# A change to a kernel

A Trainium2 kernel in Tile for eight cores. Each change is traced through the code before it is run; then its result is given, and at the end why.

## The inputs

From the reference program:

~~~python
kernel_name = 'mk_prb_d1_jaxref_r4_e408e8'
_drawn_inputs = setup_float32
def setup_float32(seed: int=0):
    np.random.seed(seed)
    _w = jnp.asarray
    def _L0_attn_setup():
        import jax, jax.numpy as jnp
        import numpy as np
        EPS = 0.0001
        key = jax.random.key(0)
        ks = jax.random.split(key, 8)
        B, S, D, N = (4, 1024, 256, 64)
        return {'tokens': jax.random.normal(ks[0], (B, S, D), dtype=jnp.float32), 'norm_w': jnp.ones((D,), dtype=jnp.float32), 'W_in': jax.random.normal(ks[1], (N, D), dtype=jnp.float32) * (1.0 / np.sqrt(D)), 'b_in': jax.random.normal(ks[2], (N,), dtype=jnp.float32) * 0.02, 'W_out': jax.random.normal(ks[3], (D, N), dtype=jnp.float32) * (1.0 / np.sqrt(N)), 'b_out': jax.random.normal(ks[4], (D,), dtype=jnp.float32) * 0.02, 'W_skip': jax.random.normal(ks[5], (D, D), dtype=jnp.float32) * (1.0 / np.sqrt(D)), 'b_skip': jax.random.normal(ks[6], (D,), dtype=jnp.float32) * 0.02, 'log_decay': jnp.zeros((N,), dtype=jnp.float32)}
    _L0_attn_in = _L0_attn_setup()
    def _L0_ffn_setup():
        import jax, jax.numpy as jnp
        import numpy as np
        B, S, H, I, E = (2, 1024, 256, 128, 8)
        key = jax.random.key(0)
        ks = jax.random.split(key, 5)
        scale_h = 1.0 / np.sqrt(H)
        scale_i = 1.0 / np.sqrt(I)
        return {'hidden_states': jax.random.normal(ks[0], (B, S, H), dtype=jnp.float32), 'gate_w': jax.random.normal(ks[1], (E, H), dtype=jnp.float32) * scale_h, 'w_gate': jax.random.normal(ks[2], (E, I, H), dtype=jnp.float32) * scale_h, 'w_up': jax.random.normal(ks[3], (E, I, H), dtype=jnp.float32) * scale_h, 'w_down': jax.random.normal(ks[4], (E, H, I), dtype=jnp.float32) * scale_i}
    _L0_ffn_in = _L0_ffn_setup()
    _d = {'L0_attn_tokens': _L0_attn_in['tokens'], 'L0_attn_norm_w': _L0_attn_in['norm_w'], 'L0_attn_W_in': _L0_attn_in['W_in'], 'L0_attn_b_in': _L0_attn_in['b_in'], 'L0_attn_W_out': _L0_attn_in['W_out'], 'L0_attn_b_out': _L0_attn_in['b_out'], 'L0_attn_W_skip': _L0_attn_in['W_skip'], 'L0_attn_b_skip': _L0_attn_in['b_skip'], 'L0_attn_log_decay': _L0_attn_in['log_decay'], 'L0_ffn_gate_w': _L0_ffn_in['gate_w'], 'L0_ffn_w_gate': _L0_ffn_in['w_gate'], 'L0_ffn_w_up': _L0_ffn_in['w_up'], 'L0_ffn_w_down': _L0_ffn_in['w_down']}
    _x0 = _d['L0_attn_tokens']
    _d['L0_attn_tokens'] = jax.random.normal(jax.random.fold_in(jax.random.key(0), 1), (2, 2048, 256), dtype=_x0.dtype)
    del _x0
    return _d
def setup_float32(seed=0):
    import zlib
    import numpy as np
    out = dict(_drawn_inputs(seed))
    spreads = {'L0_attn_norm_w': (1.0, 0.2), 'L0_attn_log_decay': (0.0, 0.485)}
    factors = {'L0_attn_b_in': 3.839, 'L0_attn_b_out': 7.522, 'L0_attn_b_skip': 7.031}
    for name, (base, spread) in spreads.items():
        noise = np.random.default_rng([zlib.crc32(name.encode()), seed]).standard_normal(out[name].shape)
        drawn = base * np.exp(spread * noise) if base else spread * noise
        out[name] = jnp.asarray(drawn.astype(out[name].dtype))
    for name, factor in factors.items():
        out[name] = (out[name] * factor).astype(out[name].dtype)
    return out
def setup_inputs():
    return {k: jnp.asarray(v).astype(jnp.bfloat16) for k, v in setup_float32(0).items()}
~~~

## The kernel

This version passes the check below.

~~~python
from concourse import bass, mybir
from concourse.replica_groups import get_cc_xor_peer_info
ET = mybir.EngineType
AF = mybir.ActivationFunctionType
ALU = mybir.AluOpType
AX = mybir.AxisListType
BF = mybir.dt.bfloat16
F32 = mybir.dt.float32
EIGHT = ("core_a", "core_b", "hbm")
E1, E2 = 1e-5, 1e-4
def input_shard_spec():
    return {
        "L0_attn_tokens": ("core_a", ("core_b", "hbm"), None),
        "L0_ffn_w_gate": (EIGHT, None, None),
        "L0_ffn_w_up": (EIGHT, None, None),
        "L0_ffn_w_down": (EIGHT, None, None),
    }
def kernel(tc, ins, outs):
    nc = tc.nc
    with (
        tc.sbuf_pool(name="sb", bufs=1) as sb,
        tc.sbuf_pool(name="wk", bufs=4) as wk,
        tc.psum_pool(name="pa", bufs=3) as pa,
        tc.psum_pool(name="pg", bufs=5) as pg,
        tc.manual_schedule(),
    ):
        body(tc, ins, outs, sb, wk, pa, pg)
def body(tc, ins, outs, sb, wk, pa, pg):
    nc = tc.nc
    V, A, P, T = nc.vector, nc.scalar, nc.gpsimd, nc.tensor
    out = outs[0]
    x = ins["L0_attn_tokens"]
    of = out[:, :, :].rearrange("b s d -> (b s) d").rearrange("(r p i) d -> i p r d", r=8, i=4)
    def tl(shape, dt, name):
        return sb.tile(shape, dt, name=name)
    def ps(shape, dt, name):
        return pg.tile(shape, dt, name=name, tag="g")
    Wg = tl([128, 8, 256], BF, "Wg")
    Wu = tl([128, 8, 256], BF, "Wu")
    Wd = tl([128, 8, 256], BF, "Wd")
    FA = tl([128, 128], BF, "FA")
    V.memset(FA[:], 0.0)
    every = [tl([128, 8, 256], BF, "every%d" % i) for i in range(4)]
    mo = [tl([128, 256], BF, "mo%d" % i) for i in range(4)]
    with tc.collective(
        replica_groups=[list(range(8))],
        shared_outs=[Wg[:], Wu[:], Wd[:], FA[:]] + [e[:] for e in every],
        sems=11,
    ) as cc:
        xt = tl([128, 4, 256], BF, "xt")
        xr = x[:, :, :].rearrange("b (p i) d -> p (b i) d", i=4)
        wgn = tl([128, 256], BF, "wgn")
        wun = tl([128, 256], BF, "wun")
        wdn = tl([128, 2, 128], BF, "wdn")
        gwn = tl([8, 256], BF, "gwn")
        wsn = tl([128, 2, 256], BF, "wsn")
        win = tl([64, 256], BF, "win")
        wo2 = tl([128, 2, 64], BF, "wo2")
        nw = tl([128, 2], BF, "nw")
        bin_ = tl([128, 1], BF, "bin_")
        ld = tl([128, 1], BF, "ld")
        ldr = ins["L0_attn_log_decay"][:].rearrange("(p o) -> p o", o=1)
        row = lambda n: ins[n][:].rearrange("(o p) -> o p", o=1)
        bbc = tl([128, 2, 256], BF, "bbc")
        for dst, src in (
            (xt[:, 0:2], xr[:, 0:2]),
            (xt[:, 2:4], xr[:, 2:4]),
            (wgn[:], ins["L0_ffn_w_gate"][0]),
            (gwn[:], ins["L0_ffn_gate_w"][:, :]),
            (wun[:], ins["L0_ffn_w_up"][0]),
            (wdn[:], ins["L0_ffn_w_down"][0].rearrange("(p j) i -> p j i", j=2)),
            (wsn[:], ins["L0_attn_W_skip"][:, :].rearrange("(c p) d -> p c d", p=128)),
            (win[:], ins["L0_attn_W_in"][:, :]),
            (wo2[:], ins["L0_attn_W_out"][:, :].rearrange("(c p) n -> p c n", p=128)),
            (bin_[64:128, :], ins["L0_attn_b_in"][:].rearrange("(p o) -> p o", o=1)),
            (bbc[:, 0], row("L0_attn_b_out").to_broadcast([128, 256])),
            (bbc[:, 1], row("L0_attn_b_skip").to_broadcast([128, 256])),
        ):
            nc.sync.dma_start(out=dst, in_=src)
        ones = tl([128, 512], BF, "ones")
        V.memset(ones[:], 1.0)
        one1 = tl([128, 1], F32, "one1")
        V.memset(one1[:], 1.0)
        scr = tl([128, 1], F32, "scr")
        A.activation(scr[:], one1[:], AF.Sqrt)
        ini = tl([128, 1], F32, "ini")
        V.memset(ini[0:64, :], 1.0)
        V.memset(ini[64:128, :], 0.0)
        eps = tl([128, 2], F32, "eps")
        V.memset(eps[:, 0:1], E1)
        V.memset(eps[:, 1:2], E1 * E2)
        csel = tl([64, 9], F32, "csel")
        V.memset(csel[:], 0.0)
        d0 = tl([64, 2, 4], F32, "d0")
        V.memset(d0[:], 0.0)
        wiT = tl([128, 2, 128], BF, "wiT")
        V.memset(wiT[:], 0.0)
        V.memset(bin_[0:64, :], 0.0)
        pid = V.partition_id()
        iot = tl([128, 128], F32, "iot")
        P.iota(iot[:], pattern=[[1, 128]], base=0, channel_multiplier=-1, allow_small_or_imprecise_dtypes=True)
        ident = tl([128, 128], BF, "ident")
        V.tensor_scalar(ident[:], iot[:], 0.0, None, ALU.is_equal)
        for dst, src in (
            (nw[:], ins["L0_attn_norm_w"][:].rearrange("(c p) -> p c", c=2)),
            (ld[0:64, :], ldr),
            (ld[64:128, :], ldr),
        ):
            P.dma_start(out=dst, in_=src)
        desc = tl([128, 8], F32, "desc")
        P.iota(desc[:], pattern=[[-1, 8]], base=8, channel_multiplier=0, allow_small_or_imprecise_dtypes=True)
        warm = pa.tile([128, 512], F32, name="warm", tag="a")
        for _ in range(4):
            T.matmul(warm[:], ones[:, :128], ones[:], start=True, stop=True)
        xT = tl([128, 2, 512], BF, "xT")
        mg = tl([128, 256], BF, "mg")
        mu = tl([128, 256], BF, "mu")
        md = tl([128, 256], BF, "md")
        def idle(n):
            for _ in range(n):
                T.matmul(warm[:, 0:128], ones[:, :128], ones[:, :128], start=True, stop=True)
        def trans(dst, src, i):
            for c in range(2):
                T.transpose(dst[:, c], src[:, i, c * 128 : c * 128 + 128], ident[:])
        def bcast(k, dst, src, pat="R p f -> S p R f"):
            inc = cc.remote_dma_broadcast_einops(dst, src[:], remote_sem=cc.sems[k], repeat=pat)
            cc.wait_inc(cc.sems[k], inc, acquire=[dst])
        def cols(i, n=1):
            return slice(i * 128, (i + n) * 128)
        for i in range(2):
            xp = ps([128, 2, 128], BF, "xp%d" % i)
            trans(xp, xt, i)
            A.copy(xT[:, :, cols(i)], xp[:])
        wpg = ps([128, 256], BF, "wpg")
        for c in range(2):
            T.transpose(wpg[:, cols(c)], wgn[:, cols(c)], ident[:])
        A.copy(mg[:], wpg[:])
        bcast(0, Wg[:], mg)
        xp2 = ps([128, 2, 128], BF, "xp2")
        xp3 = ps([128, 2, 128], BF, "xp3")
        trans(xp2, xt, 2)
        trans(xp3, xt, 3)
        A.copy(xT[:, :, cols(2)], xp2[:])
        gps = ps([128, 2, 8], BF, "gps")
        for c in range(2):
            T.transpose(gps[:, c], gwn[:, cols(c)], ident[:8, :8])
        wpu = ps([128, 256], BF, "wpu")
        for c in range(2):
            T.transpose(wpu[:, cols(c)], wun[:, cols(c)], ident[:])
        wpd = pa.tile([128, 256], BF, name="wpd", tag="a")
        for j in range(2):
            T.transpose(wpd[:, cols(j)], wdn[:, j], ident[:])
        st = tl([128, 4, 6], F32, "st")
        mv = tl([128, 4, 2], F32, "mv")
        gwT = tl([128, 2, 8], BF, "gwT")
        for i in range(4):
            V.bn_stats(st[:, i], xt[:, i])
        for i in range(4):
            V.bn_aggr(mv[:, i], st[:, i])
        V.tensor_copy(gwT[:], gps[:])
        V.tensor_copy(xT[:, :, cols(3)], xp3[:])
        sq = tl([128, 2, 4], F32, "sq")
        rs = tl([128, 2, 4], F32, "rs")
        A.activation(sq[:, 1], mv[:, :, 1], AF.Sqrt, scale=1.0 + E2, bias=eps[:, 1:2])
        A.activation(sq[:, 0], mv[:, :, 1], AF.Sqrt, bias=eps[:, 0:1])
        A.activation(scr[:], one1[:], AF.Silu)
        V.tensor_copy(mu[:], wpu[:])
        bcast(1, Wu[:], mu)
        G1 = ps([128, 8], F32, "G1")
        L = ps([128, 4, 8], F32, "L")
        for c in range(2):
            T.matmul(G1[:], ones[:, :128], gwT[:, c], start=(c == 0), stop=(c == 1))
        for i in range(4):
            for c in range(2):
                T.matmul(L[:, i], xT[:, c, cols(i)], gwT[:, c], start=(c == 0), stop=(c == 1))
        swp = pa.tile([128, 3, 256], BF, name="swp", tag="a")
        for c in range(2):
            for k in range(2):
                T.transpose(swp[:, c, cols(k)], wsn[:, k, cols(c)], ident[:])
        ips = ps([128, 2, 64], BF, "ips")
        for c in range(2):
            T.transpose(ips[:, c], win[:, cols(c)], ident[:64, :64])
        V.reciprocal(rs[:, 1], sq[:, 1])
        lt = tl([128, 4, 8], F32, "lt")
        V.tensor_tensor(
            lt[:],
            mv[:, :, 0].unsqueeze(2).to_broadcast([128, 4, 8]),
            G1[:].unsqueeze(1).to_broadcast([128, 4, 8]),
            ALU.mult,
        )
        x2 = tl([128, 4, 256], BF, "x2")
        x2T = tl([128, 2, 512], BF, "x2T")
        def mkx2(i):
            V.tensor_scalar(x2[:, i], xt[:, i], mv[:, i, 0:1], rs[:, 1, i : i + 1], ALU.subtract, ALU.mult)
        nms = tl([128, 4], F32, "nms")
        V.scalar_tensor_tensor(nms[:], mv[:, :, 0], -1.0, rs[:, 1], ALU.mult, ALU.mult)
        for i in (3, 2):
            P.tensor_scalar(x2[:, i], xt[:, i], rs[:, 1, i : i + 1], nms[:, i : i + 1], ALU.mult, ALU.add)
        x2p = [ps([128, 2, 128], BF, "x2p%d" % i) for i in range(2)]
        rp0 = ps([128, 128], F32, "rp0")
        x2p += [None, None]
        x2p[3] = ps([128, 2, 128], BF, "x2p3")
        x2p[2] = ps([128, 2, 128], BF, "x2p2")
        ups = ps([128, 512], F32, "ups")
        cps = ps([128, 512], F32, "cps")
        mkx2(0)
        trans(x2p[0], x2, 0)
        V.tensor_tensor(lt[:], L[:], lt[:], ALU.subtract)
        V.reciprocal(rs[:, 0], sq[:, 0])
        mx = tl([128, 4], F32, "mx")
        V.tensor_reduce(mx[:], lt[:], AX.X, ALU.max)
        rq = tl([128, 4], F32, "rq")
        nmr = tl([128, 4], F32, "nmr")
        V.scalar_tensor_tensor(rq[:], rs[:, 0], 0.5, sq[:, 1], ALU.mult, ALU.mult)
        V.tensor_tensor(wiT[:, :, 64:128], ips[:], nw[:].unsqueeze(2).to_broadcast([128, 2, 64]), ALU.mult)
        tv = tl([128, 4], F32, "tv")
        V.tensor_tensor(tv[:], mx[:], rs[:, 0], ALU.mult)
        th = tl([128, 4], F32, "th")
        A.activation(th[:], tv[:], AF.Tanh, scale=0.5)
        trans(x2p[3], x2, 3)
        eq = tl([128, 4, 8], F32, "eq")
        V.tensor_tensor(eq[:], lt[:], mx[:].unsqueeze(2).to_broadcast([128, 4, 8]), ALU.is_equal)
        P.tensor_tensor(eq[:], eq[:], desc[:].unsqueeze(1).to_broadcast([128, 4, 8]), ALU.mult)
        V.tensor_copy(x2T[:, :, cols(0)], x2p[0][:])
        for h in range(2):
            for c in range(2):
                T.transpose(swp[64 * h : 64 * h + 64, 2, cols(c)], wo2[:, c], ident[:])
        A.copy(x2T[:, :, cols(3)], x2p[3][:])
        G = tl([128, 2, 4], BF, "G")
        V.scalar_tensor_tensor(G[:, 0], th[:], 1.0, rq[:], ALU.add, ALU.mult)
        mkx2(1)
        V.tensor_reduce(G[:, 1], eq[:], AX.X, ALU.max)
        trans(x2p[2], x2, 2)
        A.copy(x2T[:, :, cols(2)], x2p[2][:])
        A.copy(md[:].rearrange("p (h j) -> p j h", j=2), wpd[:].rearrange("p (j h) -> p j h", j=2))
        bcast(2, Wd[:], md)
        nwf = tl([128, 2], F32, "nwf")
        P.tensor_copy(nwf[:], nw[:])
        def upt(i):
            for c in range(2):
                T.matmul(ups[:, cols(i)], wiT[:, c], x2T[:, c, cols(i)], start=(c == 0), stop=(c == 1))
        upt(0)
        rps = pa.tile([128, 512], F32, name="rps", tag="a")
        T.matmul(rp0[:], G[:, 0, 0:1].to_broadcast([128, 128]), ident[:], start=True, stop=True)
        for i in range(1, 4):
            T.matmul(rps[:, cols(i)], G[:, 0, i : i + 1].to_broadcast([128, 128]), ident[:], start=True, stop=True)
        upt(3)
        trans(x2p[1], x2, 1)
        for i in range(4):
            T.matmul(cps[:, cols(i)], G[:, 1, i : i + 1].to_broadcast([128, 128]), ident[:], start=True, stop=True)
        upt(2)
        cb = tl([128, 512], BF, "cb")
        dec = tl([128, 1], F32, "dec")
        A.activation(dec[:], ld[:], AF.Tanh, scale=0.5)
        A.copy(cb[:], cps[:])
        xsT = tl([128, 2, 512], BF, "xsT")
        mask = tl([128, 8, 512], BF, "mask")
        def mkxs(i):
            s = cols(i)
            V.tensor_tensor(xsT[:, :, s], x2T[:, :, s], (rps[:, s] if i else rp0[:]).unsqueeze(1).to_broadcast([128, 2, 128]), ALU.mult)
        def mkmask(e, eng=V):
            eng.tensor_scalar(mask[:, e], cb[:], float(8 - e), None, ALU.is_equal)
        mkxs(0)
        V.tensor_copy(x2T[:, :, cols(1)], x2p[1][:])
        V.scalar_tensor_tensor(nmr[:], mv[:, :, 0], -1.0, rs[:, 0], ALU.mult, ALU.mult)
        V.tensor_scalar(dec[:], dec[:], 0.5, 0.5, ALU.mult, ALU.add)
        mkxs(1)
        for e in range(4):
            mkmask(e)
        rb = tl([128, 256], BF, "rb")
        uT = tl([128, 512], BF, "uT")
        S = tl([128, 512], BF, "S")
        Sr = S[:].rearrange("n (p i) -> n i p", i=4)
        xres = tl([128, 4, 256], F32, "xres")
        bsum = tl([128, 256], F32, "bsum")
        r1 = tl([128, 4], F32, "r1")
        def mkres(i):
            if i < 2:
                P.tensor_scalar(xres[:, i], xt[:, i], r1[:, i : i + 1], nmr[:, i : i + 1], ALU.mult, ALU.add)
            else:
                A.activation(xres[:, i], xt[:, i], AF.Identity, scale=r1[:, i : i + 1], bias=nmr[:, i : i + 1])
            P.tensor_tensor(xres[:, i], xres[:, i], bsum[:], ALU.add)
        accs = {}
        wsT = tl([128, 2, 256], BF, "wsT")
        def acc(t):
            return accs[t][:]
        def skip(t):
            for c in range(2):
                T.matmul(acc(t), x2T[:, c, cols(t)], wsT[:, c], start=False, stop=False)
        steps = [(0, 0, 4), (1, 0, 4), (0, 4, 4), (1, 4, 4), (2, 0, 4), (2, 4, 4), (3, 0, 4), (3, 4, 2), (3, 6, 2)]
        hs, sgs, us, sms = {}, {}, {}, {}
        def up(k, part):
            t, q, n = steps[k]
            ts = slice(t * 128, t * 128 + 128)
            p_ = ps([128, n, 128], F32, part)
            W = Wg if part == "g" else Wu
            for j in range(n):
                for c in range(2):
                    T.matmul(p_[:, j], W[:, q + j, c * 128 : c * 128 + 128], xsT[:, c, ts], start=(c == 0), stop=(c == 1))
            if part == "u" and k in (0, 8):
                us[k] = p_
                return
            r_ = wk.tile([128, n, 128], BF, name="s" + part)
            if part == "g":
                A.activation(r_[:], p_[:], AF.Silu)
                sgs[k] = r_
            else:
                A.copy(r_[:], p_[:])
                us[k] = r_
        def hmul(k, part=None):
            t, q, n = steps[k]
            if part != 1:
                sms[k] = wk.tile([128, n, 128], BF, name="sm")
                V.tensor_tensor(sms[k][:], sgs[k][:], mask[:, q : q + n, cols(t)], ALU.mult)
            if part != 0:
                hs[k] = wk.tile([128, n, 128], BF, name="h")
                V.tensor_tensor(hs[k][:], us[k][:], sms[k][:], ALU.mult)
        def down(k, stop=False, part=slice(0, 4)):
            t, q, n = steps[k]
            if q == 0 and part.start == 0:
                accs[t] = pa.tile([128, 256], F32, name="acc%d" % t, tag="a")
            for j in range(n)[part]:
                T.matmul(acc(t), hs[k][:, j], Wd[:, q + j], start=(q == 0 and j == 0), stop=(stop and j == n - 1))
        woS = tl([128, 256], BF, "woS")
        def states(t, stop):
            T.matmul(acc(t), Sr[:, t], woS[:], start=False, stop=stop)
        def res(t):
            V.tensor_tensor(mo[t][:], accs[t][:], xres[:, t], ALU.add)
        up(0, "g")
        A.copy(rb[:], rps[:, 256:512])
        def mkxsp(i):
            P.tensor_tensor(
                xsT[:, :, cols(i)], x2T[:, :, cols(i)],
                rb[:, cols(i - 2)].unsqueeze(1).to_broadcast([128, 2, 128]), ALU.mult,
            )
        mkmask(7, P)
        mkxsp(2)
        mkxsp(3)
        P.tensor_scalar(r1[:], rs[:, 0], 1.0, None, ALU.add)
        P.tensor_tensor(bsum[:], bbc[:, 0], bbc[:, 1], ALU.add)
        mkres(0)
        upt(1)
        A.activation(
            uT[:].rearrange("n (p i) -> n i p", i=4), ups[:].rearrange("n (i p) -> n i p", i=4), AF.Identity, bias=bin_[:]
        )
        up(0, "u")
        mkmask(4)
        hmul(0, 0)
        mkmask(5)
        hmul(0, 1)
        for k in (1, 2):
            up(k, "g")
            up(k, "u")
        fps = ps([128, 128], F32, "fps")
        for c in range(2):
            A.activation(wsT[:, c], swp[:, c], AF.Copy, scale=nwf[:, c : c + 1])
        frow = tl([1, 64], BF, "frow")
        hmul(1, 0)
        mkmask(6)
        hmul(1, 1)
        V.tensor_tensor_scan(S[:], dec[:].to_broadcast([128, 512]), uT[:], ini[:], ALU.mult, ALU.add)
        down(0)
        up(3, "g")
        up(3, "u")
        down(1, part=slice(0, 3))
        T.matmul(fps[:], S[:, 511:512].to_broadcast([128, 128]), ident[:], start=True, stop=True)
        hmul(2, 0)
        V.tensor_copy(frow[:], fps[0:1, 64:128])
        bcast(3, FA[0:8, 0:64], frow, "R p f -> S (R p) f")
        mkres(1)
        down(1, part=slice(3, 4))
        A.copy(woS[64:128, :], swp[64:128, 2])
        woT = tl([64, 256], BF, "woT")
        A.copy(woT[:], swp[0:64, 2])
        V.tensor_copy(d0[:, :, 1:4], S[0:64, 511:512].unsqueeze(2).to_broadcast([64, 2, 3]))
        hmul(2, 1)
        up(4, "g")
        up(4, "u")
        mkres(2)
        mkres(3)
        down(2, part=slice(0, 2))
        ftp = ps([128, 8], F32, "ftp")
        T.matmul(ftp[:], FA[:], ident[:, :8], start=True, stop=True)
        fT = tl([64, 8], F32, "fT")
        V.tensor_copy(fT[:], ftp[0:64, :])
        hmul(3, 0)
        down(2, part=slice(2, 4))
        V.tensor_tensor_scan(csel[:, 1:9], d0[:].rearrange("p a b -> p (a b)"), fT[:], 0.0, ALU.mult, ALU.add)
        V.memset(csel[:, 4:5], 0.0)
        car = tl([64, 1], F32, "car")
        V.tensor_copy(car[:], csel[:, bass.ds(pid, 1)])
        V.tensor_scalar(woS[0:64, :], woT[:], car[:], None, ALU.mult)
        hmul(3, 1)
        skip(0)
        skip(1)
        up(5, "g")
        up(5, "u")
        states(0, True)
        hmul(4, 0)
        res(0)
        hmul(4, 1)
        down(3)
        states(1, True)
        up(6, "g")
        up(6, "u")
        res(1)
        hmul(5)
        down(4)
        skip(2)
        down(5)
        states(2, True)
        hmul(6)
        res(2)
        for part in "gu":
            for k in (7, 8):
                up(k, part)
        ah = [pa.tile([128, 128], F32, name="ah%d" % h, tag="a") for h in range(2)]
        def down3(k, h):
            t, q, n = steps[k]
            for j in range(n):
                T.matmul(ah[h][:], hs[k][:, j], Wd[:, q + j, cols(h)], start=(q + j == 0), stop=(q + j == 7))
        def res3(h):
            V.tensor_tensor(mo[3][:, cols(h)], ah[h][:], xres[:, 3, cols(h)], ALU.add)
        down3(6, 0)
        down3(6, 1)
        hmul(7, 0)
        hmul(8, 0)
        hmul(7, 1)
        hmul(8, 1)
        def skip3(h):
            for c in range(2):
                T.matmul(ah[h][:], x2T[:, c, cols(3)], wsT[:, c, cols(h)], start=False, stop=False)
            T.matmul(ah[h][:], Sr[:, 3], woS[:, cols(h)], start=False, stop=False)
        skip3(0)
        down3(7, 0)
        skip3(1)
        down3(8, 0)
        down3(7, 1)
        down3(8, 1)
        res3(0)
        res3(1)
        groups = [
            [(4, slice(1, 8))],
            [(5, slice(1, 8))],
            [(6, slice(1, 7)), (7, slice(7, 8))],
            [(8, slice(1, 3)), (9, slice(3, 6)), (10, slice(6, 8))],
        ]
        slot = [{q: k for k, g in gs for q in range(8)[g]} for gs in groups]
        for arm in tc.SwitchCoreId([ET.Pool, ET.SP], n=128):
            r = arm.logical % 8
            if r:
                pi = get_cc_xor_peer_info(arm.logical, r)
                def send(dst, src, k):
                    cc.remote_dma(
                        dst, src, remote_sem=cc.sems[k],
                        pid=pi.peer_pid, routing_id=pi.peer_routing_id, dma_engine_mask=pi.peer_dma_mask,
                    )
                for i in range(4):
                    send(every[i][:, r], mo[i][:], slot[i][r])
            else:
                w = [bin(get_cc_xor_peer_info(arm.logical + q, q).peer_dma_mask).count("1") for q in range(1, 8)]
                cc.wait_entry_barrier(synchronizes=[e[:] for e in every])
                for i in range(4):
                    for k, g in groups[i]:
                        cc.wait_inc(cc.sems[k], sum(([0] + w)[g]), acquire=[every[i][:, g]])
                for i in range(4):
                    nc.sync.dma_start(out=of[i][:, 0], in_=mo[i][:])
                    for k, g in groups[i]:
                        for h in (slice(1, 5), slice(5, 8)) if i == 0 else (g,):
                            nc.sync.dma_start(out=of[i][:, h], in_=every[i][:, h])
~~~

## The check

Each version is built for the chip and then run in the instruction-level simulator with its race detector on. The run must end, and the outputs must be finite and agree with the reference within bounds. A version can fail by a data race, a semaphore race, a deadlock, NaN or inf, wrong values, a read of memory that it has not written, or a refusal by the build. The simulator fills memory that was never written with NaN and refuses most reads of bytes that still belong to an earlier tile. Tile gives a tile its slot at its first write; tiles of one tag take their slots in the order in which the code first writes them, while other ready work may be reordered; a deadlock over slots is found when the kernel is built.

## Change 1, to the kernel above

~~~diff
--- before.py
+++ after.py
@@ -86,9 +86,10 @@
         ini = tl([128, 1], F32, "ini")
         V.memset(ini[0:64, :], 1.0)
         V.memset(ini[64:128, :], 0.0)
-        eps = tl([128, 2], F32, "eps")
-        V.memset(eps[:, 0:1], E1)
-        V.memset(eps[:, 1:2], E1 * E2)
+        eps = tl([128, 1], F32, "eps")
+        V.memset(eps[:], E1 * E2)
+        expo = tl([128, 4], F32, "expo")
+        V.memset(expo[:], -0.5)
         csel = tl([64, 9], F32, "csel")
         V.memset(csel[:], 0.0)
         d0 = tl([64, 2, 4], F32, "d0")
@@ -157,12 +158,14 @@
             V.bn_stats(st[:, i], xt[:, i])
         for i in range(4):
             V.bn_aggr(mv[:, i], st[:, i])
+        va = tl([128, 4], F32, "va")
+        V.tensor_scalar(va[:], mv[:, :, 1], E1, None, ALU.add)
         V.tensor_copy(gwT[:], gps[:])
         V.tensor_copy(xT[:, :, cols(3)], xp3[:])
-        sq = tl([128, 2, 4], F32, "sq")
+        sq = tl([128, 4], F32, "sq")
         rs = tl([128, 2, 4], F32, "rs")
-        A.activation(sq[:, 1], mv[:, :, 1], AF.Sqrt, scale=1.0 + E2, bias=eps[:, 1:2])
-        A.activation(sq[:, 0], mv[:, :, 1], AF.Sqrt, bias=eps[:, 0:1])
+        P.tensor_tensor(rs[:, 0], va[:], expo[:], ALU.pow)
+        A.activation(sq[:], mv[:, :, 1], AF.Sqrt, scale=1.0 + E2, bias=eps[:])
         A.activation(scr[:], one1[:], AF.Silu)
         V.tensor_copy(mu[:], wpu[:])
         bcast(1, Wu[:], mu)
@@ -180,7 +183,7 @@
         ips = ps([128, 2, 64], BF, "ips")
         for c in range(2):
             T.transpose(ips[:, c], win[:, cols(c)], ident[:64, :64])
-        V.reciprocal(rs[:, 1], sq[:, 1])
+        V.reciprocal(rs[:, 1], sq[:])
         lt = tl([128, 4, 8], F32, "lt")
         V.tensor_tensor(
             lt[:],
@@ -206,13 +209,11 @@
         mkx2(0)
         trans(x2p[0], x2, 0)
         V.tensor_tensor(lt[:], L[:], lt[:], ALU.subtract)
-        V.reciprocal(rs[:, 0], sq[:, 0])
         mx = tl([128, 4], F32, "mx")
         V.tensor_reduce(mx[:], lt[:], AX.X, ALU.max)
         rq = tl([128, 4], F32, "rq")
         nmr = tl([128, 4], F32, "nmr")
-        V.scalar_tensor_tensor(rq[:], rs[:, 0], 0.5, sq[:, 1], ALU.mult, ALU.mult)
-        V.tensor_tensor(wiT[:, :, 64:128], ips[:], nw[:].unsqueeze(2).to_broadcast([128, 2, 64]), ALU.mult)
+        V.scalar_tensor_tensor(rq[:], rs[:, 0], 0.5, sq[:], ALU.mult, ALU.mult)
         tv = tl([128, 4], F32, "tv")
         V.tensor_tensor(tv[:], mx[:], rs[:, 0], ALU.mult)
         th = tl([128, 4], F32, "th")
@@ -220,17 +221,17 @@
         trans(x2p[3], x2, 3)
         eq = tl([128, 4, 8], F32, "eq")
         V.tensor_tensor(eq[:], lt[:], mx[:].unsqueeze(2).to_broadcast([128, 4, 8]), ALU.is_equal)
-        P.tensor_tensor(eq[:], eq[:], desc[:].unsqueeze(1).to_broadcast([128, 4, 8]), ALU.mult)
         V.tensor_copy(x2T[:, :, cols(0)], x2p[0][:])
+        V.tensor_tensor(eq[:], eq[:], desc[:].unsqueeze(1).to_broadcast([128, 4, 8]), ALU.mult)
         for h in range(2):
             for c in range(2):
                 T.transpose(swp[64 * h : 64 * h + 64, 2, cols(c)], wo2[:, c], ident[:])
         A.copy(x2T[:, :, cols(3)], x2p[3][:])
         G = tl([128, 2, 4], BF, "G")
         V.scalar_tensor_tensor(G[:, 0], th[:], 1.0, rq[:], ALU.add, ALU.mult)
+        V.tensor_tensor(wiT[:, :, 64:128], ips[:], nw[:].unsqueeze(2).to_broadcast([128, 2, 64]), ALU.mult)
+        V.tensor_reduce(G[:, 1], eq[:], AX.X, ALU.max)
         mkx2(1)
-        V.tensor_reduce(G[:, 1], eq[:], AX.X, ALU.max)
-        trans(x2p[2], x2, 2)
         A.copy(x2T[:, :, cols(2)], x2p[2][:])
         A.copy(md[:].rearrange("p (h j) -> p j h", j=2), wpd[:].rearrange("p (j h) -> p j h", j=2))
         bcast(2, Wd[:], md)
@@ -239,15 +240,16 @@
         def upt(i):
             for c in range(2):
                 T.matmul(ups[:, cols(i)], wiT[:, c], x2T[:, c, cols(i)], start=(c == 0), stop=(c == 1))
-        upt(0)
         rps = pa.tile([128, 512], F32, name="rps", tag="a")
         T.matmul(rp0[:], G[:, 0, 0:1].to_broadcast([128, 128]), ident[:], start=True, stop=True)
         for i in range(1, 4):
             T.matmul(rps[:, cols(i)], G[:, 0, i : i + 1].to_broadcast([128, 128]), ident[:], start=True, stop=True)
+        upt(0)
         upt(3)
-        trans(x2p[1], x2, 1)
+        trans(x2p[2], x2, 2)
         for i in range(4):
             T.matmul(cps[:, cols(i)], G[:, 1, i : i + 1].to_broadcast([128, 128]), ident[:], start=True, stop=True)
+        trans(x2p[1], x2, 1)
         upt(2)
         cb = tl([128, 512], BF, "cb")
         dec = tl([128, 1], F32, "dec")
~~~

### Trace

1. The diff, hunk by hunk.
 - `eps` shrinks to [128,1] holding `E1 * E2`. `expo` [128,4] F32 is new, filled with -0.5.
 - `va` = variance + `E1` on V. `sq` shrinks to [128,4]. `rs[:, 0]` now comes from `P.tensor_tensor(..., ALU.pow)`, and one Sqrt goes away.
 - `V.reciprocal(rs[:, 1], sq[:])` has a new operand.
 - The reciprocal for `rs[:, 0]` is removed, `rq` reads `sq[:]`, and the `wiT` multiply leaves its place.
 - The `eq` by `desc` multiply moves from P to V, after the copy out of `x2p[0]`.
 - The `wiT` multiply and the `G[:, 1]` reduction now stand before `mkx2(1)`. `trans(x2p[2], x2, 2)` leaves its place.
 - `upt(0)` moves behind the `rp0` and `rps` matmuls. `trans(x2p[2], x2, 2)` reappears after `upt(3)`, and `trans(x2p[1], x2, 1)` goes behind the `cps` matmuls.

2. Does `eps` still cover its readers? The remaining Sqrt uses `bias=eps[:]`, [128,1], written by `V.memset(eps[:], E1 * E2)`. The reader of column 0 is deleted. No printed line still indexes `eps[:, 1:2]`. Closed.

3. Is the new `rs[:, 0]` the same value? Before it was 1/sqrt(var + 1e-5). Now `va` = var + 1e-5 is raised to -0.5. The variance is non-negative, so the base is at least about 1e-5 and the power is finite. `va` is written on V after all four `V.bn_aggr` calls, and `expo` is memset in full early. All three operands are [128,4] F32 in SBUF, so P touches no PSUM. The Trainium skill does not say whether GpSimd evaluates `pow`; nothing printed refuses it.

4. Who reads `rs[:, 0]`? `rq`, `tv`, `nmr` and `r1` all come after the P instruction in the code, and the tile framework tracks that write. `sq[:]` feeds `reciprocal(rs[:, 1])` and `rq` = rs0 * 0.5 * sq, the same formula as before. The shapes [128,4] agree.

5. Is the `eq` move safe? The order on V is `is_equal` into `eq`, the copy of `x2p[0]`, the multiply by `desc`, then `V.tensor_reduce(G[:, 1], eq[:], ...)`. `desc` is written by `P.iota` far above, a cross-engine dependency on a tracked tile. Both inputs are SBUF and start at partition 0, so no quadrants are mixed. Closed.

6. Is `wiT` complete before its first reader? Columns 64:128 are written by the moved V multiply, whose inputs are `ips` in PSUM and `nw` in SBUF, hence one PSUM tensor input. The first reader, `upt(0)`, is now further down. Columns 0:64 come from the memset. The write precedes the read in code. Closed.

7. Slots of tag `g`, five buffers. First-write order around here, before: G1, L, ips, x2p0, x2p3, x2p2, ups, rp0, x2p1, cps. After: G1, L, ips, x2p0, x2p3, rp0, ups, x2p2, cps, x2p1.
 - With G1, L, ips, x2p0 and x2p3 occupying five slots, `rp0` can take G1's once `lt` has been multiplied, `ups` can take L's after the subtract, `x2p2` and `cps` those of ips and x2p0 after the `wiT` multiply and the copy, and `x2p1` that of x2p3 after A's copy.
 - Those releases are V and A reads that do not need the later tiles. The `G[:, 0]` and `G[:, 1]` needed by the PE do not depend on `x2p2` or `x2p1`. No cycle shows from the slot counts.

8. Does `x2p[1]` still reach its reader after its write? `trans(x2p[1], x2, 1)` stands after the `cps` matmuls, and `V.tensor_copy(x2T[:, :, cols(1)], x2p[1][:])` comes later, after `mkxs(0)`. `x2[:, 1]` is written by `mkx2(1)` earlier. Write first, then read. Closed.

9. The same question for `x2p[2]`. Its only reader is `A.copy(x2T[:, :, cols(2)], x2p[2][:])`. That line is unchanged context: it stands directly after `mkx2(1)` and before the copy into `md`. Its only writer is now `trans(x2p[2], x2, 2)`, placed after `upt(0)`, the `rp0`/`rps` matmuls and `upt(3)`. In code order the read of the whole [128, 2, 128] tile comes before any write to it.

10. Could a dependency turn the order round? Dependencies are built from the access history in the traced order. For the copy there is no earlier write of `x2p[2]`, so no read-after-write edge exists; the later transpose would at most wait for the copy as a write after a read. No second copy of `x2p[2]` into `x2T` follows. `upt(2)`, `mkxsp(2)` and `skip(2)` then consume whatever the copy took.

11. What does the copy meet? The tile has no slot yet, since a slot is given at the first write. Whatever bank stands behind the name, its bytes at that time are unwritten or belong to an earlier tile of tag `g` such as G1, L or ips. The simulator refuses a read of bytes of an earlier tile, and unwritten bytes are NaN. Reordering other ready work cannot help, because a copy ordered ahead of its producer has nothing to wait for.

12. Remaining places. `upt(0)` before `upt(3)` writes disjoint columns of `ups`, each column group with its own start and stop, one after the other. The transposes `x2p[2]` and `x2p[1]` use their own banks. Nothing further.

13. Weighing. The read of `x2p[2]` ahead of its only write is certain on every schedule and comes before any wrong value reaches an output. A build that objects to a tile without a slot, or a stall over it, is the lesser alternative; the `pow` on P is a small open point. The forecast is a failure by reading memory not yet written.

Verdict before the run: it reads memory that it has not written, or goes out of bounds (chance of passing: 3 in 100).

### Result

The version failed with a data race.

~~~text
concourse.bass_interp.WorkerRaceCondition: Worker process crashed during simulation: 1 (exit code 1), 2 (exit code 1), 3 (exit code 1), 4 (exit code 1), 5 (exit code 1), 6 (exit code 1), 7 (exit code 1)
Worker 1 raised bass_rust.PsumBankConflict: PSUM bank conflict (core 0): Activation READ(x2p2_274) and the earlier DVE READ(x2p0_270) both use PSUM bank 4, partitions 0-31, and nothing orders them: the earlier instruction is DVE instruction #34 and engine Activation is only synchronized with DVE instructions through #32. Two engines may not access one 2048-byte PSUM bank within the same 32-partition quadrant at the same time, reads included and whether or not their bytes overlap (here partitions 0-127 on DVE and 0-127 on Activation): the bank is one single-ported RAM per partition and the hard [cut]
Prior Instruction I-294 : DVE TensorCopy wait:S[PE_88]>=38 out=[dt.bfloat16@x2T_265_set:[[1024, 128], [512, 2], [1, 128]]] in=[dt.bfloat16@x2p0_270_set:[[256, 128], [1, 256]]]  update:S[DVE_88]++1 layer=timed_kernel
Current Instruction I-306 : ACT TensorCopy out=[dt.bfloat16@x2T_265_set+256:[[1024, 128], [512, 2], [1, 128]]] in=[dt.bfloat16@x2p2_274_set:[[256, 128], [1, 256]]]  update:S[Activation_88]++1 layer=timed_kernel
Prior Instruction Traceback:
File "kernel.py", line 27, in kernel
body(tc, ins, outs, sb, wk, pa, pg)
File "kernel.py", line 224, in body
V.tensor_copy(x2T[:, :, cols(0)], x2p[0][:])
~~~

## Trying a fix

Steps 9 to 11 found it: I-306, the Activation read of `x2p2_274`, precedes its only write. With no producer to wait for, it meets bank 4 unordered against I-294, the DVE read of `x2p0_270`. Moving the copy behind the transpose keeps the change's PE order.

~~~diff
--- before.py
+++ after.py
@@ -233,5 +233,4 @@
         V.tensor_reduce(G[:, 1], eq[:], AX.X, ALU.max)
         mkx2(1)
-        A.copy(x2T[:, :, cols(2)], x2p[2][:])
         A.copy(md[:].rearrange("p (h j) -> p j h", j=2), wpd[:].rearrange("p (j h) -> p j h", j=2))
         bcast(2, Wd[:], md)
@@ -248,4 +247,5 @@
         upt(3)
         trans(x2p[2], x2, 2)
+        A.copy(x2T[:, :, cols(2)], x2p[2][:])
         for i in range(4):
             T.matmul(cps[:, cols(i)], G[:, 1, i : i + 1].to_broadcast([128, 128]), ident[:], start=True, stop=True)
~~~

The copy now waits for the transpose, which waits for its slot's last reader, and `upt(2)` still follows. In tag `g`, `x2p2` can take the slot of `x2p0` after V's copy out of `x2p[0]`, and neither needs the later copy, so no slot cycle appears. The copy into `md` no longer stands behind it. The `pow` on `P` remains the main open point, since its values were not compared in the failed run. Chance of passing: 88 in 100.

The patched version passed the check.

The run confirms that writing `x2p[2]` before its copy clears the bank conflict and that `pow` on `P` passes in the simulator; the patched version was not run on a chip. The patch cures the fault. It keeps the PE order of change 1 and gives up only the early place of the copy in the ScalarE order. Moving `trans(x2p[2], x2, 2)` back above the copy is another place to mend, but takes back that part of the change.

## Why change 1 failed

The deciding rule comes from the detector's message: two engines may not access one PSUM bank and quadrant unordered, reads included. Before the change, the transposes came first in the new slot and had to follow the slot's previous reader; the ScalarE copy followed them, so one chain protected both the data and the bank.

A chip would compute wrong values (not run). The Trainium skill's PSUM page measures ScalarE reads overlapping VectorE reads as a `PSUM_COLLISION` with wrong data; without overlap, the copy would still take bytes that are not `x2p[2]`.

The trace in hindsight. Steps 9 and 10 found the real defect. Step 11 went wrong in the consequence: it goes straight from "Whatever bank stands behind the name" to the memory check, assuming that this check fires first. It did not ask which engine last used that bank and whether ScalarE was ordered behind it. The missing edge of step 10 pointed to the answer: the slots of tag `g` are recycled among tiles that V and A read, and a copy without a producer need not be ordered behind the other engine.

Step 11 gave "G1, L or ips" as examples of the earlier tile; the message shows `x2p0`. Its "The tile has no slot yet" did not leave the read without an address. Step 13 carries the error into its forecast of an unwritten read. Step 7's list of first writes is right, but it does not place the early read of `x2p2`, which precedes the first access of `rp0`; it also paired `x2p2` with the slot of `ips`, while the message puts it in the bank of `x2p0`. Step 3's open point about `pow` on P is settled for the simulator by the patched version, which keeps that line and passes.

To carry over. When a PSUM tile's writer is moved below a reader on another engine, the reader loses the wait for its data and, unless something else orders it, its ordering behind the bank's previous user, so check for an unordered same-bank access before assuming that the failure will be an unwritten read.
